# A change to a kernel

A Trainium2 kernel in raw Bass for eight cores. Each change is traced through the code before it is run; then its result is given, and at the end why.

## The inputs

From the reference program:

~~~python
kernel_name = 'mk_seq_preln_d2_jaxref_1024_8b3606'
~~~

The reference program's inputs, by name, type and shape, before any split over the cores:

~~~text
L0_attn_x: float32 [8, 2048, 1024]
L0_attn_Wq: float32 [1024, 1024]
L0_attn_bq: float32 [1024]
L0_attn_Wk: float32 [1024, 1024]
L0_attn_bk: float32 [1024]
L0_attn_Wv: float32 [1024, 1024]
L0_attn_bv: float32 [1024]
L0_attn_Wo: float32 [1024, 1024]
L0_attn_bo: float32 [1024]
L0_attn_decay_params: float32 [16, 2]
L0_attn_mix_weights: float32 [16, 2]
L0_ffn_weight: float32 [1024, 1024]
L0_ffn_bias: float32 [1024]
L1_attn_Wq: float32 [1024, 1024]
L1_attn_bq: float32 [1024]
L1_attn_Wk: float32 [1024, 1024]
L1_attn_bk: float32 [1024]
L1_attn_Wv: float32 [1024, 1024]
L1_attn_bv: float32 [1024]
L1_attn_Wo: float32 [1024, 1024]
L1_attn_bo: float32 [1024]
L1_attn_ln_gamma: float32 [1024]
L1_attn_ln_beta: float32 [1024]
L1_ffn_w_gate: float32 [2816, 1024]
L1_ffn_w_up: float32 [2816, 1024]
L1_ffn_w_down: float32 [1024, 2816]
~~~

## The kernel

This version passes the check below. Parts that the changes do not touch are left out, as marked.

~~~python
import numpy as np
import ml_dtypes
from contextlib import ExitStack
import concourse.bass as bass
import concourse.mybir as mybir
from concourse.bass_utils import run_bass_kernel_spmd
F32 = mybir.dt.float32
BF16 = mybir.dt.bfloat16
F16 = mybir.dt.float16
AF = mybir.ActivationFunctionType
ALU = mybir.AluOpType
AX = mybir.AxisListType
# ... lines 13 to 15 left out
NT = T // 128
# ... lines 17 to 24 left out
class Space:
    def __init__(self, nc, prefix, at):
        self.nc, self.prefix, self.at = nc, prefix, at
    def __call__(self, name, shape, dtype):
        size = int(np.prod(shape[1:])) * mybir.dt.size(dtype)
        t = self.nc.alloc_sbuf_tensor_at(self.prefix + name, shape, dtype, offset=self.at)
        self.at += (size + 31) // 32 * 32
        assert self.at <= SB_END, (self.prefix + name, self.at)
# ... lines 33 to 35 left out
        self.sem = nc.alloc_semaphore(name)
# ... lines 37 to 40 left out
class Common:
    def __init__(self, nc):
# ... lines 43 to 45 left out
        self.lst = sp("lst", [128, NT * 16], F32)
        self.bo = [sp(f"bo{i}", [1, D], BF16) for i in range(2)]
        sp.at = SB_LOW + 8192
# ... lines 49 to 52 left out
        self.rest = sp.at
# ... lines 54 to 60 left out
def layer_norm_stats(v, x, lst, c, bn, nbn, mean_var):
    for i in range(2):
        v.bn_stats(lst[:, c + 6 * i:c + 6 * i + 6], x[:, i * 512:(i + 1) * 512]).then_inc(bn, 1)
    v.wait_ge(bn, nbn)
    v.bn_aggr(lst[:, c + 12:c + 14], lst[:, c:c + 12]).then_inc(mean_var, 1)
FP8 = mybir.dt.float8e4
U16 = mybir.dt.uint16
ROUND = float(2 ** 22)
def block_scales(v, dv, xg, bm, nblk, qmax, eps):
    v.wait_ge(dv.sem, dv.n)
    v.tensor_reduce(bm[:, 0:nblk].unsqueeze(2), xg, AX.X, ALU.max,
# ... lines 72 to 74 left out
    v.tensor_scalar(bm[:, nblk:2 * nblk], bm[:, 0:nblk], 1.0 / qmax, eps,
                    ALU.mult, ALU.max).then_inc(dv.sem, dv.up())
    yield
    v.wait_ge(dv.sem, dv.n)
    v.reciprocal(bm[:, 2 * nblk:3 * nblk], bm[:, nblk:2 * nblk]).then_inc(dv.sem, dv.up())
    yield
def quant_fp6(v, dv, x_ap, out_ap, scr, nblk, done, blk=32):
    W = nblk * blk
    bm, q = scr["bm"], scr["q8"]
    xg = x_ap.rearrange("p (n i) -> p n i", i=blk)
    yield from block_scales(v, dv, xg, bm, nblk, 7.5, 1e-30)
    rb = bm[:, 2 * nblk:3 * nblk].unsqueeze(2).broadcast_to([128, nblk, blk])
    scb = bm[:, nblk:2 * nblk].unsqueeze(2).broadcast_to([128, nblk, blk])
    qg = q[:, 0:W].rearrange("p (n i) -> p n i", i=blk)
    v.wait_ge(dv.sem, dv.n)
    v.tensor_scalar_mul(bm[:, 2 * nblk:3 * nblk], bm[:, 2 * nblk:3 * nblk], 2.0 ** -6).then_inc(dv.sem, dv.up())
    yield
    v.tensor_scalar_mul(bm[:, nblk:2 * nblk], bm[:, nblk:2 * nblk], 2.0 ** 6).then_inc(dv.sem, dv.up())
    yield
    v.wait_ge(dv.sem, dv.n)
    v.tensor_tensor(qg, xg, rb, ALU.mult, saturate=False).then_inc(dv.sem, dv.up())
    yield
    v.wait_ge(dv.sem, dv.n)
    v.tensor_tensor(out_ap.rearrange("p (n i) -> p n i", i=blk), qg, scb, ALU.mult).then_inc(done, 1)
    yield
class Prep:
    def __init__(self, nc, nm, at, jobs, slab, quant, blk):
        sb = Space(nc, nm, at)
        self.units = [(w, s, c, s0, ww) for w, s, nch, width, ww in jobs
                      for c in range(nch) for s0 in range(0, width, ww)]
# ... lines 105 to 107 left out
        self.scr["bm"] = sb("bm", [128, 3 * slab // blk], F32)
# ... lines 109 to 143 left out
class Prep4:
    def __init__(self, nc, nm, at, jobs):
        sb = Space(nc, nm, at)
        self.units = [(w, s, c, s0, ww) for w, s, nch, width, ww in jobs
                      for c in range(nch) for s0 in range(0, width, ww)]
# ... lines 149 to 151 left out
        self.bm = [sb(f"bm{i}", [128, 192], F32) for i in range(2)]
# ... lines 153 to 156 left out
        self.step = [nc.alloc_semaphore(f"{nm}lane_steps{i}") for i in range(2)]
# ... lines 158 to 178 left out
    def lane(self, v, lane):
        for u in range(lane, len(self.units), 2):
            ww = self.units[u][4]
            nb, k, sem = ww // 16, 7 * (u // 2), self.step[lane]
            y, q, mag, bm, x = self.y[lane], self.q[lane], self.mag[lane], self.bm[lane], self.wch[u % 4]
# ... lines 184 to 188 left out
            v.tensor_reduce(bm[:, 0:nb].unsqueeze(2), xg, AX.X, ALU.max, apply_absolute_value=True).then_inc(sem, 1)
            yield
            v.wait_ge(sem, k + 1)
            v.tensor_scalar(bm[:, 64:64 + nb], bm[:, 0:nb], 1.0 / 6.0, 1e-12, ALU.mult, ALU.max).then_inc(sem, 1)
            yield
            v.wait_ge(sem, k + 2)
            v.reciprocal(bm[:, 128:128 + nb], bm[:, 64:64 + nb]).then_inc(sem, 1)
            yield
            v.wait_ge(sem, k + 3)
            v.tensor_tensor(yg, xg, bm[:, 128:128 + nb].unsqueeze(2).broadcast_to([128, nb, 16]), ALU.mult).then_inc(sem, 1)
# ... lines 199 to 204 left out
            v.scalar_tensor_tensor(out=y[:, 0:ww], in0=mag[:, 0:ww], scalar=1.5 * ROUND, in1=y[:, 0:ww],
                                   op0=ALU.max, op1=ALU.add).then_inc(sem, 1)
            yield
            v.wait_ge(sem, k + 6)
            v.scalar_tensor_tensor(out=q[:, 0:ww], in0=mag[:, 0:ww], scalar=1.5 * ROUND, in1=y[:, 0:ww],
                                   op0=ALU.max, op1=ALU.subtract).then_inc(sem, 1)
# ... lines 211 to 214 left out
            v.tensor_tensor(self.wqb[u % 4][:, 0:ww].rearrange("p (n i) -> p n i", i=16),
                            q[:, 0:ww].rearrange("p (n i) -> p n i", i=16),
                            bm[:, 64:64 + nb].unsqueeze(2).broadcast_to([128, nb, 16]), ALU.mult).then_inc(self.quantised, 1)
# ... lines 218 to 227 left out
def build_fused():
# ... lines 229 to 233 left out
    def attn_dram(layer, pre):
        d = {}
        for nm, shape in (("wqT", [D, D]), ("wkT", [D, D]), ("wvT", [D, D]),
                          ("woT", [D, D]), ("bq_pc", [128, NC]), ("bk_pc", [128, NC]),
                          ("bv_row", [1, D]), ("bo_row", [1, D])):
            d[nm] = nc.dram_tensor(pre + nm, shape, F32, kind="ExternalInput")
# ... lines 240 to 271 left out
def heads(nc, dv, pre, layer, cm, dram, x_d, prep):
    ctx = ExitStack()
    sb = Space(nc, pre, cm.rest)
    def ps(name, shape, dtype=F32):
        return ctx.enter_context(nc.psum_tensor(pre + name, shape, dtype))
    def sem(name):
        return nc.alloc_semaphore(pre + name)
    LAG = 3 if layer == 0 else 2
    NE, NM = LAG + 2, 3
# ... lines 281 to 285 left out
    if layer == 0:
        lst = sb("lst", [128, 2 * 16], F32)
# ... lines 288 to 293 left out
        xt = [a32[:, i * D:(i + 1) * D] for i in range(2)] + [qkb[j][1].bitcast(F32)[:, 0:D] for j in range(2)]
# ... lines 295 to 297 left out
        assert sb.at <= cm.wo_at
# ... lines 299 to 307 left out
    lnd, rc, at = sem("sums_log"), sem("recip"), sem("attn_written")
    if layer == 0:
        bv_in, wv_in, c_one, eye_in = sem("bv_in"), sem("wv_in"), sem("ones_set"), sem("eye_in")
        x_in = [sem(f"x_in{i}") for i in range(4)]
        bn, mv_s, ln_s, rstd_s, u_s = sem("bn"), sem("mean_var"), sem("ln_var"), sem("rstd"), sem("u_written")
        tr, cp = sem("transposed"), sem("u_fm_copied")
# ... lines 314 to 319 left out
    def gpsimd_heads(g):
# ... lines 321 to 323 left out
        for hp in range(NHP):
# ... lines 325 to 333 left out
            for j, src in enumerate((dram["wqT"], dram["wkT"])):
                g.dma_start(out=wqk[hp % 2][:, j * D:(j + 1) * D].rearrange("p (c f) -> p c f", c=NC),
                            in_=src.ap().rearrange("(c p) f -> p c f", p=128)
# ... lines 337 to 348 left out
    def sync_heads(sp):
        def load_x(t):
            if t >= 4:
                sp.wait_ge(u_s, t - 3)
            sp.dma_start(out=xt[t % 4], in_=x_d.ap()[t * 128:(t + 1) * 128, :]).then_inc(x_in[t % 4], 16)
        if layer == 0:
# ... lines 355 to 359 left out
            sp.dma_start(out=bvb, in_=dram["bv_row"].ap().broadcast_to([128, D])).then_inc(bv_in, 16)
            sp.dma_start(out=dist, in_=cm.dist.ap().broadcast_to([16, NG])).then_inc(dist_in, 16)
# ... lines 362 to 374 left out
    def vector_heads(v):
        def decays():
# ... lines 377 to 380 left out
            v.tensor_scalar(dm[:, 2:4], dm[:, 2:4], dm[:, 4:5], None, ALU.subtract).then_inc(mix_v, 1)
        def mix():
            v.wait_ge(mix_a, 2)
            v.tensor_reduce(dm[:, 5:6], dm[:, 2:4], AX.X, ALU.add).then_inc(mix_v, 1)
            v.wait_ge(mix_v, 4)
            v.reciprocal(dm[:, 6:7], dm[:, 5:6]).then_inc(mix_v, 1)
            v.wait_ge(mix_v, 5)
            v.tensor_scalar(dm[:, 2:4], dm[:, 2:4], dm[:, 6:7], 0.125, ALU.mult, ALU.mult).then_inc(mix_v, 1)
        def table(k):
            cw = min(1024, NG - 1024 * k)
            v.wait_ge(g_a, 2 * k + 2)
            v.tensor_tensor(gtab[:, 1024 * k:1024 * k + cw], gtmp[0][:, 0:cw], gtmp[1][:, 0:cw], ALU.add).then_inc(g_v, 1)
        def stats(t):
            v.wait_ge(x_in[t % 4], 16 * (t // 4 + 1))
            if t >= 2:
                v.wait_ge(u_s, t - 1)
            layer_norm_stats(v, xt[t % 4], lst, (t % 2) * 16, bn, 2 * t + 2, mv_s)
        def normalise(t):
            c0 = (t % 2) * 16
            v.wait_ge(rstd_s, t + 1)
            if t >= 2:
                v.wait_ge(tr, t - 1)
            v.tensor_scalar(ubf[t % 2], xt[t % 4], lst[:, c0 + 12:c0 + 13], lst[:, c0 + 14:c0 + 15],
                            ALU.subtract, ALU.mult).then_inc(u_s, 1)
        def v_copy(t):
# ... lines 406 to 408 left out
            v.tensor_tensor(v_all[:, t * D:(t + 1) * D], psS[t % 2][:], bvb, ALU.add).then_inc(ve, 1)
        if layer == 0:
# ... lines 411 to 413 left out
            stats(0)
            for t in range(NT):
                if t + 1 < NT:
                    stats(t + 1)
# ... lines 418 to 432 left out
        def weigh(b):
            v.wait_ge(rc, b + 1)
            v.tensor_mul(attn[:, (b // 4) * T + (b % 4) * 512:(b // 4) * T + (b % 4 + 1) * 512],
                         pA[b % 2][:], rec[:]).then_inc(at, 1)
        def qk_copy(i):
# ... lines 438 to 441 left out
            v.tensor_scalar(qkb[j][hp % 2][:, ts * 512:(ts + 1) * 512], pqk(i)[:],
                            (bq, bk)[j][:, hp:hp + 1], None, ALU.add).then_inc(qe, 1)
        if layer == 0:
            for g in range(NSTEP):
                hp, qb, kc = g // 64, g // 16 % 4, g % 16
                if g % 64 == 0:
                    v.wait_ge(em_in[hp % 2], 32 * (hp // 2 + 1))
                c0 = (T - 1) + qb * 512 - kc * 128
# ... lines 450 to 456 left out
                v.tensor_tensor(m3, p3, e3, ALU.mult).then_inc(mk, 1)
# ... lines 458 to 474 left out
    def scalar_heads(s):
        def rstd(t):
            c0 = (t % 2) * 16
            s.wait_ge(mv_s, t + 1)
            s.activation(out=lst[:, c0 + 15:c0 + 16], in_=lst[:, c0 + 13:c0 + 14], func=AF.Ln, bias=epsb[:, 0:1]).then_inc(ln_s, 1)
            s.wait_ge(ln_s, t + 1)
            s.activation(out=lst[:, c0 + 14:c0 + 15], in_=lst[:, c0 + 15:c0 + 16], func=AF.Exp,
                         scale=np.float32(-0.5)).then_inc(rstd_s, 1)
        def u_copy(t):
            s.wait_ge(tr, t + 1)
            s.activation(out=u_fm[:].rearrange("p (c w) -> p c w", c=NC)[:, :, t * 128:(t + 1) * 128],
                         in_=ptr[t % 2][:].rearrange("p (c w) -> p c w", c=NC), func=AF.Identity,
                         bias=np.float32(0.0)).then_inc(cp, 1)
        def qk_copy(i):
# ... lines 489 to 492 left out
            s.activation(out=qkb[j][hp % 2][:, ts * 512:(ts + 1) * 512], in_=pqk(i)[:], func=AF.Identity,
                         bias=(bq, bk)[j][:, hp:hp + 1]).then_inc(qe, 1)
        def table(k):
# ... lines 496 to 500 left out
            for n in range(2):
                s.activation(out=gtmp[n][:, 0:cw], in_=dist[:, 1024 * k:1024 * k + cw], func=AF.Exp, scale=dm[:, n:n + 1],
                             bias=dm[:, 2 + n:3 + n]).then_inc(g_a, 1)
        if layer == 0:
            s.wait_ge(c_one, 1)
            rstd(0)
            for t in range(NT):
                if t + 1 < NT:
                    rstd(t + 1)
# ... lines 510 to 524 left out
        def recip(b):
# ... lines 526 to 528 left out
            if b:
                s.wait_ge(at, b)
            s.activation(out=rec[:], in_=lsum[:], func=AF.Exp, scale=np.float32(-1.0)).then_inc(rc, 1)
        for g in range(NSTEP):
# ... lines 533 to 539 left out
            else:
                s.wait_ge(sc, g + 1)
                s.activation(out=ebf[g % NE][:], in_=psS[g % 2][:], func=AF.Exp,
                             scale=np.float32(0.125)).then_inc(ex, 1)
# ... lines 544 to 546 left out
    def tensor_heads(pe):
        def transposes(t):
# ... lines 549 to 555 left out
            inst.then_inc(tr, 1)
# ... lines 557 to 568 left out
        def qk_project(i, c):
            hp, (j, ts) = i // 8, GROUPS[i % 8]
            if c == 0:
# ... lines 572 to 575 left out
                elif i >= 2:
# ... lines 577 to 594 left out
        def scores(g):
            hp, qb, kc = g // 64, g // 16 % 4, g % 16
            qsl, ksl = slice(qb * 512, (qb + 1) * 512), slice(kc * 128, (kc + 1) * 128)
# ... lines 598 to 605 left out
        def weighted(g):
            hp, b, kc = g // 64, g // 16, g % 16
            vb = kc * D + hp * 128
            e, first, last = ebf[g % NE], kc == 0, kc == NT - 1
            pe.wait_ge(ex, g + 1)
            if first and b >= 2:
                pe.wait_ge(at, b - 1)
            pe.matmul(pA[b % 2][0:64, :], v_all[:, vb:vb + 64], e[:, 0:512], start=first, stop=last, tile_position=(0, 0))
            pe.matmul(pA[b % 2][64:128, :], v_all[:, vb + 64:vb + 128], e[:, 512:1024], start=first, stop=last,
# ... lines 615 to 617 left out
            pe.matmul(pB[0:64, :], ones[:, 0:64], e[:, 0:512], start=first, stop=last, tile_position=(0, 0))
            pe.matmul(pB[64:128, :], ones[:, 0:64], e[:, 512:1024], start=first, stop=last,
# ... lines 620 to 635 left out
def rows0(nc, cm, dA, dC, x_d, y_d, stg, fb_d):
    ctx = ExitStack()
    sb = Space(nc, "r0_", cm.rest)
    def ps(name, shape, dtype=F32):
        return ctx.enter_context(nc.psum_tensor("r0_" + name, shape, dtype))
    def sem(name):
        return nc.alloc_semaphore("r0_" + name)
# ... lines 643 to 647 left out
    lstb = cm.lst
    xt = [sb(f"xt{i}", [128, D], F32) for i in range(4)]
    u32 = sb("u32", [128, D], F32)
    q8, bm = sb("q8", [128, D], FP8), sb("bm", [128, 3 * 32], F32)
    xqb, xqT = [sb(f"xqb{i}", [128, D], BF16) for i in range(2)], [sb(f"xqT{i}", [128, D], BF16) for i in range(2)]
    ub = [sb(f"ub{i}", [128, D], BF16) for i in range(3)]
    assert sb.at <= cm.wo_at
# ... lines 655 to 658 left out
    om, oa, bna, mva, rsa, ua = sem("projected"), sem("added"), sem("bn"), sem("mean_var"), sem("rstd"), sem("u")
# ... lines 660 to 664 left out
    def sync_r0(sp):
        def load(t):
            if t >= 4:
                sp.wait_ge(st[t % 4], 16 * (t // 4))
            sp.dma_start(out=xt[t % 4][:], in_=x_d.ap()[t * 128:(t + 1) * 128, :]).then_inc(x_in[t % 4], 16)
# ... lines 670 to 674 left out
        sp.dma_start(out=bvb[:], in_=dC["bv_row"].ap().broadcast_to([128, D])).then_inc(bv_in, 16)
        for t in range(NT):
# ... lines 677 to 679 left out
            sp.dma_start(out=y_d.ap()[t * 128:(t + 1) * 128, :], in_=xt[t % 4][:]).then_inc(st[t % 4], 16)
# ... lines 681 to 684 left out
    def gpsimd_r0(g):
# ... lines 686 to 690 left out
        for hp in range(2):
            for j, src in enumerate((dC["wqT"], dC["wkT"])):
                g.dma_start(out=cm.wqk[hp][:, j * D:(j + 1) * D].rearrange("p (c f) -> p c f", c=NC),
                            in_=src.ap().rearrange("(c p) f -> p c f", p=128)
                            [:, :, hp * 128:(hp + 1) * 128]).then_inc(cm.qk_in[1][hp], 16)
    def vector_r0(v):
        def quant(t):
# ... lines 698 to 702 left out
            v.tensor_reduce(bm[:, 0:32].unsqueeze(2), u3, AX.X, ALU.max, apply_absolute_value=True).then_inc(q.sem, q.up())
            v.wait_ge(q.sem, q.n)
            v.tensor_scalar(bm[:, 32:64], bm[:, 0:32], 2.0 ** 6 / 7.5, 2.0 ** 6 * 1e-30, ALU.mult, ALU.max).then_inc(q.sem, q.up())
            v.wait_ge(q.sem, q.n)
            v.reciprocal(bm[:, 64:96], bm[:, 32:64]).then_inc(q.sem, q.up())
            v.wait_ge(q.sem, q.n)
            v.tensor_tensor(q3, u3, bm[:, 64:96].unsqueeze(2).broadcast_to([128, 32, 32]), ALU.mult,
# ... lines 710 to 713 left out
            v.tensor_tensor(xqb[t % 2][:].rearrange("p (n i) -> p n i", i=32), q3,
                            bm[:, 32:64].unsqueeze(2).broadcast_to([128, 32, 32]), ALU.mult).then_inc(xq, 1)
        for t in range(NT + 3):
            if t < NT:
                v.wait_ge(x_in[t % 4], 16 * (t // 4 + 1))
                v.wait_ge(om, t + 1)
                v.tensor_add(xt[t % 4][:], po[:], xt[t % 4][:]).then_inc(oa, 1)
# ... lines 721 to 723 left out
                layer_norm_stats(v, xt[t % 4], lsta, (t % 2) * 16, bna, 2 * t + 2, mva)
            if 3 <= t:
# ... lines 726 to 728 left out
                v.tensor_tensor(v_all[:, (t - 3) * D:(t - 2) * D], pv[:], bvb[:], ALU.add).then_inc(vc, 1)
            if t < NT:
                quant(t)
            if 1 <= t <= NT:
# ... lines 733 to 735 left out
                v.tensor_add(xt[k % 4][:], pf[:], xt[k % 4][:]).then_inc(fa, 1)
                v.wait_ge(fa, k + 1)
                layer_norm_stats(v, xt[k % 4], lstb, k * 16, bnb, 2 * k + 2, mvb)
    def scalar_r0(s):
        def rstd(lst, c, out):
            s.activation(out=lst[:, c:c + 1], in_=lst[:, c + 13:c + 14], func=AF.Ln, bias=cm.epsb[:, 0:1]).then_inc(small.sem, small.up())
            s.wait_ge(small.sem, small.n)
            s.activation(out=lst[:, c + 14:c + 15], in_=lst[:, c:c + 1], func=AF.Exp, scale=np.float32(-0.5)).then_inc(small.sem, small.up())
            s.activation(out=lst[:, c + 1:c + 2], in_=lst[:, c + 12:c + 13], func=AF.Copy, scale=np.float32(-1.0)).then_inc(small.sem, small.up())
            s.wait_ge(small.sem, small.n)
            s.activation(out=lst[:, c + 15:c + 16], in_=lst[:, c + 1:c + 2], func=AF.Copy, scale=lst[:, c + 14:c + 15]).then_inc(out, 1)
        for t in range(NT + 2):
            if t < NT:
                c = (t % 2) * 16
                s.wait_ge(mva, t + 1)
                rstd(lsta, c, rsa)
# ... lines 752 to 754 left out
                s.activation(out=u32[:], in_=xt[t % 4][:], func=AF.Identity, scale=lsta[:, c + 14:c + 15],
                             bias=lsta[:, c + 15:c + 16]).then_inc(ua, 1)
# ... lines 757 to 766 left out
            if 1 <= t <= NT:
                k, c = t - 1, (t - 1) * 16
                s.wait_ge(mvb, k + 1)
                rstd(lstb, c, rsb)
# ... lines 771 to 773 left out
                s.activation(out=ub[k % 3][:], in_=xt[k % 4][:], func=AF.Identity, scale=lstb[:, c + 14:c + 15],
                             bias=lstb[:, c + 15:c + 16]).then_inc(ubs, 1)
# ... lines 776 to 843 left out
def rows1(nc, cm, dram, x_d, y_d, stgs):
    ctx = ExitStack()
    sb = Space(nc, "r1_", SB_LOW + 8192 + NHP * T * 2 + NC * D * 2)
    def ps(name, shape, dtype=F32):
        return ctx.enter_context(nc.psum_tensor("r1_" + name, shape, dtype))
    def sem(name):
        return nc.alloc_semaphore("r1_" + name)
    attn, ones, wo, lst = cm.attn, cm.ones, cm.wo[1], cm.lst
    gb = sb("gb", [128, 2 * D], F32)
    xt = [sb(f"xt{i}", [128, D], F32) for i in range(3)]
# ... lines 854 to 857 left out
    first_down = -(-(sb.at - WD_AT) // (2 * D))
# ... lines 859 to 861 left out
    om, us, ya, bn, mv, ln, rs, zs, xb, xo = (sem("projected"), sem("u"), sem("y"), sem("bn"), sem("mean_var"),
                                              sem("ln_var"), sem("rstd"), sem("z"), sem("x_beta"), sem("x_next"))
    chunks = [(wgT, stgs[0], c, I_DIM) for c in range(NC)] + [(wuT, stgs[1], c, I_DIM) for c in range(NC)]
    chunks += [(wdT, stgs[2], c, D) for c in range(first_down, NI)]
    def sync_r1(sp):
        def load(t):
            if t >= 3:
                sp.wait_ge(st[t % 3], 16 * (t // 3))
            sp.dma_start(out=xt[t % 3][:], in_=x_d.ap()[t * 128:(t + 1) * 128, :]).then_inc(x_in[t % 3], 16)
# ... lines 871 to 873 left out
                         transpose=True).then_inc(cm.w_loaded, 16)
        load(0)
        sp.dma_start(out=gb[:], in_=dram["gb"].ap().broadcast_to([128, 2 * D])).then_inc(gb_in, 16)
        load(1)
        done = 0
        for t in range(NT):
            if t + 2 < NT:
                load(t + 2)
            while done < len(chunks) * (t + 1) // NT:
                weights(done)
                done += 1
            sp.wait_ge(xo, t + 1)
            sp.dma_start(out=y_d.ap()[t * 128:(t + 1) * 128, :], in_=xt[t % 3][:]).then_inc(st[t % 3], 16)
        for i in range(3):
            sp.wait_ge(st[i], 16 * len(range(i, NT, 3)))
    def gpsimd_r1(g):
        g.wait_ge(gb_in, 16)
        for t in range(NT):
            g.wait_ge(us, t + 1)
            g.tensor_tensor(xt[t % 3][:], xt[t % 3][:], gb[:, D:2 * D], ALU.add).then_inc(xb, 1)
    def vector_r1(v):
        def finish(t):
            c = (t % 2) * 16
            v.wait_ge(rs, t + 1)
            v.wait_ge(zs, t + 1)
            v.wait_ge(xb, t + 1)
            v.scalar_tensor_tensor(out=xt[t % 3][:], in0=yv[t % 2][:], scalar=lst2[:, c + 14:c + 15], in1=xt[t % 3][:],
                                   op0=ALU.mult, op1=ALU.add).then_inc(xo, 1)
        v.wait_ge(gb_in, 16)
        for t in range(NT):
            c = (t % 2) * 16
            v.wait_ge(us, t + 1)
            v.wait_ge(om, t + 1)
            v.tensor_add(yv[t % 2][:], po[t % 2][:], yv[t % 2][:]).then_inc(ya, 1)
            v.wait_ge(ya, t + 1)
            if t >= 2:
                v.wait_ge(xo, t - 1)
            layer_norm_stats(v, yv[t % 2], lst2, c, bn, 2 * t + 2, mv)
            if t:
                finish(t - 1)
            v.wait_ge(mv, t + 1)
            v.scalar_tensor_tensor(out=yv[t % 2][:], in0=yv[t % 2][:], scalar=lst2[:, c + 12:c + 13], in1=gb[:, 0:D],
                                   op0=ALU.subtract, op1=ALU.mult).then_inc(zs, 1)
        finish(NT - 1)
    def scalar_r1(s):
        def u(t):
            c = t * 16
            s.wait_ge(x_in[t % 3], 16 * (t // 3 + 1))
            if t >= 2:
                s.wait_ge(xo, t - 1)
            s.activation(out=yv[t % 2][:], in_=xt[t % 3][:], func=AF.Identity, scale=lst[:, c + 14:c + 15],
                         bias=lst[:, c + 15:c + 16]).then_inc(us, 1)
        u(0)
        for t in range(NT):
            c = (t % 2) * 16
            s.wait_ge(mv, t + 1)
            s.activation(out=lst2[:, c + 15:c + 16], in_=lst2[:, c + 13:c + 14], func=AF.Ln, bias=cm.epsb[:, 0:1]).then_inc(ln, 1)
            s.wait_ge(ln, t + 1)
            s.activation(out=lst2[:, c + 14:c + 15], in_=lst2[:, c + 15:c + 16], func=AF.Exp, scale=np.float32(-0.5)).then_inc(rs, 1)
            if t + 1 < NT:
                u(t + 1)
    def tensor_r1(pe):
        pe.wait_ge(cm.wo_in[1], 16)
        for t in range(NT):
            if t >= 2:
                pe.wait_ge(ya, t - 1)
            for fs in range(2):
                fsl = slice(fs * 512, (fs + 1) * 512)
                for g in range(NHP):
                    pe.matmul(po[t % 2][:, fsl], attn[:, g * T + t * 128:g * T + (t + 1) * 128],
                              wo[:, g * D + fs * 512:g * D + (fs + 1) * 512], start=(g == 0), stop=False)
                inst = pe.matmul(po[t % 2][:, fsl], ones[0:1, :], cm.bo[1][0:1, fsl], start=False, stop=True)
            inst.then_inc(om, 1)
    with nc.Block() as block:
        block.sync(sync_r1)
        block.gpsimd(gpsimd_r1)
        block.vector(vector_r1)
        block.scalar(scalar_r1)
        block.tensor(tensor_r1)
    ctx.close()
# ... lines 954 to 967 stand in the diff
        if m >= LT:
            groups.append(("h", (m - LT) // NK, (m - LT) % NK))
        if k in (4, 5) and t + 1 < NT:
            groups.append(("x", t + 1, k - 4))
    return pieces, {p: n for n, p in enumerate(pieces)}, {p: n for n, p in enumerate(groups)}
def ffn1(nc, cm, x_d, y_d, stg_d, weights):
    ctx = ExitStack()
    sb = Space(nc, "f1_", SB_LOW + 8192)
    def ps(name, shape, dtype=F32):
# ... lines 977 to 983 stand in the diff
    xt = [sb(f"xt{i}", [128, D], F32) for i in range(3)]
    src = [sb(f"src{i}", [128, 512], F32) for i in range(2)]
# ... lines 986 to 993 stand in the diff
    ptr = [ps(f"ptr{i}", [128, 1024], BF16) for i in range(2)]
    pg, pu = [ps(f"pg{i}", [128, 512]) for i in range(2)], [ps(f"pu{i}", [128, 512]) for i in range(2)]
    pd = ps("pd", [128, 1024])
    mh_set, wd_in = sem("mh_set"), sem("wd_in")
    x_in, st = [sem(f"x_in{i}") for i in range(3)], [sem(f"stored{i}") for i in range(3)]
    bn, mean_var, var, rstd = sem("bn"), sem("mean_var"), sem("var_eps"), sem("rstd")
    gm, um, sil = sem("gate"), sem("up"), sem("gate_silu")
    sw, rd, scl, rcp, ys = sem("src_written"), sem("block_max"), sem("scale"), sem("recip"), sem("scaled")
# ... lines 1002 to 1007 stand in the diff
    def load(sp, t):
        if t >= 3:
            sp.wait_ge(st[t % 3], 16 * (t // 3))
        sp.dma_start(out=xt[t % 3][:], in_=x_d.ap()[t * 128:(t + 1) * 128, :]).then_inc(x_in[t % 3], 16)
    def sync_f1(sp):
        load(sp, 0)
        load(sp, 1)
        for ic in range(first_down):
            sp.dma_start(out=wdT[:, ic * D:(ic + 1) * D], in_=stg_d.ap()[:, ic * 128:(ic + 1) * 128],
                         transpose=True).then_inc(wd_in, 16)
        for t in range(NT):
            if t + 2 < NT:
                load(sp, t + 2)
            sp.wait_ge(ad, t + 1)
            sp.dma_start(out=y_d.ap()[t * 128:(t + 1) * 128, :], in_=xt[t % 3][:]).then_inc(st[t % 3], 16)
# ... lines 1023 to 1040 stand in the diff
            v.bn_aggr(lst[:, c + 12:c + 14], lst[:, c:c + 12]).then_inc(mean_var, 1)
            v.wait_ge(mean_var, t + 1)
            v.tensor_scalar_add(lst[:, c + 14:c + 15], lst[:, c + 13:c + 14], LNEPS).then_inc(var, 1)
        def add(t):
            v.wait_ge(dn, NK * (t + 1))
            v.tensor_add(xt[t % 3][:], pd[:], xt[t % 3][:]).then_inc(ad, 1)
# ... lines 1047 to 1088 stand in the diff
            v.wait_ge(ab, n + 1)
            if n >= 1:
                v.wait_ge(nq, n)
            v.scalar_tensor_tensor(out=tv[:, 0:w], in0=av[n % 2][:, 0:w], scalar=1.5 * ROUND, in1=yv[n % 2][:, 0:w],
                                   op0=ALU.max, op1=ALU.add).then_inc(ts, 1)
# ... lines 1094 to 1140 stand in the diff
            w = width(pieces[n])
            s.wait_ge(ys, n + 1)
# ... lines 1143 to 1148 stand in the diff
            if t >= 2:
                s.wait_ge(um, NK * (t - 1))
            s.activation(out=xqT[t % 2][:, half * 512:(half + 1) * 512], in_=ptr[e % 2][:, 0:512], func=AF.Identity,
                         bias=np.float32(0.0)).then_inc(ev, 1)
        def copy_h(m):
            p = ("h", m // NK, m % NK)
            e, w = group[p], width(p)
            s.wait_ge(tr, e + 1)
            if m >= 3:
# ... lines 1158 to 1183 stand in the diff
        def transposes(p):
            e, n = group[p], at[p]
            pe.wait_ge(qs, n + 1)
            if e >= 2:
                pe.wait_ge(ev, e - 1)
            for c in range(width(p) // 128):
                inst = pe.transpose(ptr[e % 2][:, c * 128:(c + 1) * 128], qb[n % NQ][:, c * 128:(c + 1) * 128], eye[:])
            inst.then_inc(tr, 1)
        def gate_up(m):
            t, k = m // NK, m % NK
            i0, i1 = ISL[k]
            if k == 0:
                pe.wait_ge(ev, group[("x", t, 1)] + 1)
            if m >= 2:
                pe.wait_ge(sil, m - 1)
            for c in range(NC):
                inst = pe.matmul(pg[m % 2][:, 0:i1 - i0], xqT[t % 2][:, c * 128:(c + 1) * 128],
# ... lines 1201 to 1207 stand in the diff
            inst.then_inc(um, 1)
        def down(m):
            t, k = m // NK, m % NK
            i0, i1 = ISL[k]
            if m == 0:
                pe.wait_ge(wd_in, 16 * first_down)
            pe.wait_ge(ev, group[("h", t, k)] + 1)
            if k == 0 and t:
                pe.wait_ge(ad, t)
            for ic in range(i0 // 128, i1 // 128):
                for fs in range(2):
                    inst = pe.matmul(pd[:, fs * 512:(fs + 1) * 512], hqT[m % 3][:, ic * 128 - i0:ic * 128 - i0 + 128],
                                     wdT[:, ic * D + fs * 512:ic * D + (fs + 1) * 512],
                                     start=(ic == 0), stop=(ic == NI - 1))
            inst.then_inc(dn, 1)
        transposes(("x", 0, 0))
        transposes(("x", 0, 1))
        pe.wait_ge(cm.w_loaded, 16 * (2 * NC + NI - first_down))
        for m in range(NT * NK + LT + 1):
            t, k = m // NK, m % NK
            if t < NT:
                gate_up(m)
            if LT <= m < NT * NK + LT:
                transposes(("h", (m - LT) // NK, (m - LT) % NK))
            if k in (4, 5) and t + 1 < NT:
                transposes(("x", t + 1, k - 4))
            if m > LT:
                down(m - LT - 1)
    with nc.Block() as block:
        block.sync(sync_f1)
        block.gpsimd(gpsimd_f1)
        block.vector(vector_f1)
        block.scalar(scalar_f1)
        block.tensor(tensor_f1)
    ctx.close()
def _attn_host_inputs(Wq, bq, Wk, bk, Wv, bv, Wo, bo):
    d = {}
    d["wqT"] = np.ascontiguousarray(Wq.T)
    d["wkT"] = np.ascontiguousarray(Wk.T)
    d["wvT"] = np.ascontiguousarray(Wv.T)
    d["woT"] = np.ascontiguousarray(Wo.T)
    d["bq_pc"] = np.ascontiguousarray(bq.reshape(NC, 128).T)
    d["bk_pc"] = np.ascontiguousarray(bk.reshape(NC, 128).T)
    d["bv_row"] = np.ascontiguousarray(bv.reshape(1, D))
    d["bo_row"] = np.ascontiguousarray(bo.reshape(1, D))
    return d
_progs = {}
def _get_prog(name, builder):
    if name not in _progs:
        _progs[name] = builder()
    return _progs[name]
def kernel(L0_attn_x, L0_attn_Wq, L0_attn_bq, L0_attn_Wk, L0_attn_bk,
           L0_attn_Wv, L0_attn_bv, L0_attn_Wo, L0_attn_bo,
           L0_attn_decay_params, L0_attn_mix_weights,
           L0_ffn_weight, L0_ffn_bias,
           L1_attn_Wq, L1_attn_bq, L1_attn_Wk, L1_attn_bk, L1_attn_Wv,
           L1_attn_bv, L1_attn_Wo, L1_attn_bo, L1_attn_ln_gamma,
           L1_attn_ln_beta, L1_ffn_w_gate, L1_ffn_w_up, L1_ffn_w_down):
    ncore = 8
    f32 = np.float32
    x = np.ascontiguousarray(np.asarray(L0_attn_x, dtype=f32))
    cores = list(range(ncore))
    ins = {}
    for pre, args in (
            ("a0_", (L0_attn_Wq, L0_attn_bq, L0_attn_Wk, L0_attn_bk,
                     L0_attn_Wv, L0_attn_bv, L0_attn_Wo, L0_attn_bo)),
            ("a1_", (L1_attn_Wq, L1_attn_bq, L1_attn_Wk, L1_attn_bk,
                     L1_attn_Wv, L1_attn_bv, L1_attn_Wo, L1_attn_bo))):
        h = _attn_host_inputs(*[np.asarray(a, f32) for a in args])
        ins.update({pre + k: v for k, v in h.items()})
    ins["a0_dpmix"] = np.ascontiguousarray(np.concatenate(
        [np.asarray(L0_attn_decay_params, f32), np.asarray(L0_attn_mix_weights, f32)], axis=1))
    ins["a1_gb"] = np.ascontiguousarray(np.concatenate(
        [np.asarray(L1_attn_ln_gamma, f32),
         np.asarray(L1_attn_ln_beta, f32)]).reshape(1, 2 * D))
    ins["f0_w"] = np.ascontiguousarray(np.asarray(L0_ffn_weight, f32))
    ins["f0_b_row"] = np.ascontiguousarray(np.asarray(L0_ffn_bias, f32).reshape(1, D))
    ins["f1_wg"] = np.ascontiguousarray(np.asarray(L1_ffn_w_gate, f32))
    ins["f1_wu"] = np.ascontiguousarray(np.asarray(L1_ffn_w_up, f32))
    ins["f1_wd"] = np.ascontiguousarray(np.asarray(L1_ffn_w_down, f32))
# ... lines 1288 to 1293 left out
~~~

## The check

Each version is built for the chip and then run in the instruction-level simulator with its race detector on. The run must end, and the outputs must be finite and agree with the reference within bounds. A version can fail by a data race, a semaphore race, a deadlock, NaN or inf, wrong values, a read of memory that it has not written, or a refusal by the build. The simulator fills memory that was never written with NaN and refuses most reads of bytes that still belong to an earlier tile.

## Change 1, to the kernel above

~~~diff
--- before.py
+++ after.py
@@ -954,14 +954,14 @@
     return wdT, wgT, wuT, first_down
 ISL = [(k * 512, min((k + 1) * 512, I_DIM)) for k in range(6)]
 NK = len(ISL)
-LT = 3
+LT = 4
 def ffn1_order():
     pieces = [("x", 0, 0), ("x", 0, 1)]
     for t in range(NT):
         for k in range(NK):
             pieces.append(("h", t, k))
-            if k in (1, 2) and t + 1 < NT:
-                pieces.append(("x", t + 1, k - 1))
+            if k in (0, 2) and t + 1 < NT:
+                pieces.append(("x", t + 1, k // 2))
     groups = [("x", 0, 0), ("x", 0, 1)]
     for m in range(NT * NK + LT):
         t, k = m // NK, m % NK
@@ -977,7 +977,7 @@
         return ctx.enter_context(nc.psum_tensor("f1_" + name, shape, dtype))
     def sem(name):
         return nc.alloc_semaphore("f1_" + name)
-    NQ = 6
+    NQ = 8
     wdT, wgT, wuT, first_down = weights
     eye, mh = cm.eye, sb("mh", [128, 1], F32)
     lst = sb("lst", [128, 2 * 16], F32)
@@ -986,8 +986,8 @@
     sg = [sb(f"sg{i}", [128, 512], F32) for i in range(2)]
     yv = [sb(f"y{i}", [128, 512], F32) for i in range(2)]
     av = [sb(f"a{i}", [128, 512], BF16) for i in range(2)]
-    tv, qv = sb("t", [128, 512], F32), sb("q", [128, 512], BF16)
-    bm = [sb(f"bm{i}", [128, 96], F32) for i in range(2)]
+    tv, qv = sb("t", [128, 512], F32), [sb(f"q{i}", [128, 512], BF16) for i in range(2)]
+    bm = [sb(f"bm{i}", [128, 96], F32) for i in range(4)]
     qb = [sb(f"qb{i}", [128, 512], BF16) for i in range(NQ)]
     xqT = [sb(f"xqT{i}", [128, D], BF16) for i in range(2)]
     hqT = [sb(f"hqT{i}", [128, 512], BF16) for i in range(3)]
@@ -1002,6 +1002,7 @@
     ab, ts, nq, qs = sem("magnitude"), sem("summed"), sem("rounded"), sem("quantised")
     tr, ev = sem("transposed"), sem("transposes_copied")
     dn, ad = sem("down"), sem("added")
+    nmr, xs = sem("negative_mean_rstd"), sem("x_normalised")
     pieces, at, group = ffn1_order()
     def width(p):
         return 512 if p[0] == "x" else ISL[p[2]][1] - ISL[p[2]][0]
@@ -1023,18 +1024,40 @@
         for i in range(3):
             sp.wait_ge(st[i], 16 * len(range(i, NT, 3)))
     def gpsimd_f1(g):
-        g.memset(mh[:], -0.5).then_inc(mh_set, 1)
-        g.wait_ge(mh_set, 1)
-        for t in range(NT):
+        def rstd_mean(t):
             c = (t % 2) * 16
             g.wait_ge(var, t + 1)
             g.tensor_tensor(lst[:, c + 15:c + 16], lst[:, c + 14:c + 15], mh[:], ALU.pow).then_inc(rstd, 1)
+            g.wait_ge(rstd, t + 1)
+            g.tensor_scalar(lst[:, c + 14:c + 15], lst[:, c + 12:c + 13], lst[:, c + 15:c + 16], -1.0,
+                            ALU.mult, ALU.mult).then_inc(nmr, 1)
+        def out(n):
+            w = width(pieces[n])
+            g.wait_ge(nq, n + 1)
+            if n >= NQ:
+                g.wait_ge(tr, group[pieces[n - NQ]] + 1)
+            g.tensor_tensor(qb[n % NQ][:, 0:w].rearrange("p (b i) -> p b i", i=16),
+                            qv[n % 2][:, 0:w].rearrange("p (b i) -> p b i", i=16),
+                            bm[n % 4][:, 32:32 + w // 16].unsqueeze(2).broadcast_to([128, w // 16, 16]),
+                            ALU.mult).then_inc(qs, 1)
+        g.memset(mh[:], -0.5).then_inc(mh_set, 1)
+        g.wait_ge(mh_set, 1)
+        rstd_mean(0)
+        out(0)
+        out(1)
+        rstd_mean(1)
+        for n in range(2, len(pieces)):
+            if n + 2 < len(pieces):
+                what, t, k = pieces[n + 2]
+                if what == "h" and k == 0 and t + 1 < NT:
+                    rstd_mean(t + 1)
+            out(n)
     def vector_f1(v):
         def stats(t):
             c = (t % 2) * 16
             v.wait_ge(x_in[t % 3], 16 * (t // 3 + 1))
             if t >= 2:
-                v.wait_ge(sw, at[("x", t - 2, 1)] + 1)
+                v.wait_ge(xs, 2 * t - 2)
             for i in range(2):
                 v.bn_stats(lst[:, c + 6 * i:c + 6 * i + 6], xt[t % 3][:, i * 512:(i + 1) * 512]).then_inc(bn, 1)
             v.wait_ge(bn, 2 * t + 2)
@@ -1047,42 +1070,41 @@
         def front_source(n):
             what, t, k = pieces[n]
             w = width(pieces[n])
-            if n >= 2:
-                v.wait_ge(ys, n - 1)
-            if what == "x":
-                c = (t % 2) * 16
-                v.wait_ge(rstd, t + 1)
-                v.tensor_scalar(src[n % 2][:], xt[t % 3][:, k * 512:(k + 1) * 512], lst[:, c + 12:c + 13],
-                                lst[:, c + 15:c + 16], ALU.subtract, ALU.mult).then_inc(sw, 1)
-            else:
+            if what == "h":
                 m = NK * t + k
+                if n >= 2:
+                    v.wait_ge(ys, n - 1)
                 v.wait_ge(um, m + 1)
                 v.wait_ge(sil, m + 1)
                 v.tensor_tensor(src[n % 2][:, 0:w], pu[m % 2][:, 0:w], sg[m % 2][:, 0:w], ALU.mult).then_inc(sw, 1)
         def front_max(n):
+            what, t, k = pieces[n]
             w = width(pieces[n])
-            v.wait_ge(sw, n + 1)
-            if n >= 2:
-                v.wait_ge(qs, n - 1)
-            v.tensor_reduce(bm[n % 2][:, 0:w // 16].unsqueeze(2), src[n % 2][:, 0:w].rearrange("p (b i) -> p b i", i=16),
+            if what == "h":
+                v.wait_ge(sw, NK * t + k + 1)
+            else:
+                v.wait_ge(xs, 2 * t + k + 1)
+            if n >= 4:
+                v.wait_ge(qs, n - 3)
+            v.tensor_reduce(bm[n % 4][:, 0:w // 16].unsqueeze(2), src[n % 2][:, 0:w].rearrange("p (b i) -> p b i", i=16),
                             AX.X, ALU.max, apply_absolute_value=True).then_inc(rd, 1)
         def front_scale(n):
             nb = width(pieces[n]) // 16
             v.wait_ge(rd, n + 1)
-            v.tensor_scalar(bm[n % 2][:, 32:32 + nb], bm[n % 2][:, 0:nb], 1.0 / 6.0, 1e-12,
+            v.tensor_scalar(bm[n % 4][:, 32:32 + nb], bm[n % 4][:, 0:nb], 1.0 / 6.0, 1e-12,
                             ALU.mult, ALU.max).then_inc(scl, 1)
         def front_recip(n):
             nb = width(pieces[n]) // 16
             v.wait_ge(scl, n + 1)
-            v.reciprocal(bm[n % 2][:, 64:64 + nb], bm[n % 2][:, 32:32 + nb]).then_inc(rcp, 1)
-        def front_scaled(n):
+            v.reciprocal(bm[n % 4][:, 64:64 + nb], bm[n % 4][:, 32:32 + nb]).then_inc(rcp, 1)
+        def scaled(n):
             w = width(pieces[n])
             v.wait_ge(rcp, n + 1)
             if n >= 2:
                 v.wait_ge(ts, n - 1)
             v.tensor_tensor(yv[n % 2][:, 0:w].rearrange("p (b i) -> p b i", i=16),
                             src[n % 2][:, 0:w].rearrange("p (b i) -> p b i", i=16),
-                            bm[n % 2][:, 64:64 + w // 16].unsqueeze(2).broadcast_to([128, w // 16, 16]),
+                            bm[n % 4][:, 64:64 + w // 16].unsqueeze(2).broadcast_to([128, w // 16, 16]),
                             ALU.mult).then_inc(ys, 1)
         def back_sum(n):
             w = width(pieces[n])
@@ -1094,47 +1116,46 @@
         def back_round(n):
             w = width(pieces[n])
             v.wait_ge(ts, n + 1)
-            if n >= 1:
-                v.wait_ge(qs, n)
-            v.scalar_tensor_tensor(out=qv[:, 0:w], in0=av[n % 2][:, 0:w], scalar=1.5 * ROUND, in1=tv[:, 0:w],
+            if n >= 2:
+                v.wait_ge(qs, n - 1)
+            v.scalar_tensor_tensor(out=qv[n % 2][:, 0:w], in0=av[n % 2][:, 0:w], scalar=1.5 * ROUND, in1=tv[:, 0:w],
                                    op0=ALU.max, op1=ALU.subtract).then_inc(nq, 1)
-        def back_out(n):
-            w = width(pieces[n])
-            v.wait_ge(nq, n + 1)
-            if n >= NQ:
-                v.wait_ge(tr, group[pieces[n - NQ]] + 1)
-            v.tensor_tensor(qb[n % NQ][:, 0:w].rearrange("p (b i) -> p b i", i=16),
-                            qv[:, 0:w].rearrange("p (b i) -> p b i", i=16),
-                            bm[n % 2][:, 32:32 + w // 16].unsqueeze(2).broadcast_to([128, w // 16, 16]),
-                            ALU.mult).then_inc(qs, 1)
+        N = len(pieces)
         stats(0)
-        for n in range(len(pieces) + 1):
-            last = n == len(pieces)
-            if n == 2:
-                back_sum(1)
-                back_round(1)
-                back_out(1)
-            if not last:
-                front_source(n)
-            if n and n != 2:
+        front_max(0)
+        front_max(1)
+        for step in (front_scale, front_recip, scaled):
+            step(0)
+            step(1)
+        for n in range(2):
+            back_sum(n)
+            back_round(n)
+        stats(1)
+        front_source(2)
+        front_max(2)
+        front_scale(2)
+        front_recip(2)
+        front_source(3)
+        front_max(3)
+        for n in range(2, N + 1):
+            if n < N:
+                scaled(n)
+            if n > 2:
                 back_sum(n - 1)
-            if not last:
-                front_max(n)
-            if n and n != 2:
+            if n + 1 < N:
+                front_scale(n + 1)
+            if n > 2:
                 back_round(n - 1)
-            if not last:
-                front_scale(n)
-            if n and n != 2:
-                back_out(n - 1)
-            if last:
-                break
-            front_recip(n)
-            what, t, k = pieces[n]
-            if what == "h" and k == 0 and t + 1 < NT:
-                stats(t + 1)
-            if what == "h" and k == LT and t:
-                add(t - 1)
-            front_scaled(n)
+            if n + 1 < N:
+                front_recip(n + 1)
+            if n + 2 < N:
+                what, t, k = pieces[n + 2]
+                if what == "h" and k == 0 and t + 1 < NT:
+                    stats(t + 1)
+                if what == "h" and k == LT + 1 and t:
+                    add(t - 1)
+                front_source(n + 2)
+                front_max(n + 2)
         add(NT - 1)
     def scalar_f1(s):
         def magnitude(n):
@@ -1143,6 +1164,21 @@
             if n >= 2:
                 s.wait_ge(nq, n - 1)
             s.activation(out=av[n % 2][:, 0:w], in_=yv[n % 2][:, 0:w], func=AF.Abs, scale=np.float32(ROUND)).then_inc(ab, 1)
+        def silu(m):
+            t, k = m // NK, m % NK
+            w = ISL[k][1] - ISL[k][0]
+            s.wait_ge(gm, m + 1)
+            if m >= 2:
+                s.wait_ge(sw, m - 1)
+            s.activation(out=sg[m % 2][:, 0:w], in_=pg[m % 2][:, 0:w], func=AF.Silu).then_inc(sil, 1)
+        def x_source(n):
+            what, t, k = pieces[n]
+            c = (t % 2) * 16
+            if n >= 2:
+                s.wait_ge(ys, n - 1)
+            s.wait_ge(nmr, t + 1)
+            s.activation(out=src[n % 2][:], in_=xt[t % 3][:, k * 512:(k + 1) * 512], func=AF.Identity,
+                         scale=lst[:, c + 15:c + 16], bias=lst[:, c + 14:c + 15]).then_inc(xs, 1)
         def copy_x(t, half):
             e = group[("x", t, half)]
             s.wait_ge(tr, e + 1)
@@ -1158,26 +1194,27 @@
                 s.wait_ge(dn, m - 2)
             s.activation(out=hqT[m % 3][:, 0:w], in_=ptr[e % 2][:, 0:w], func=AF.Identity,
                          bias=np.float32(0.0)).then_inc(ev, 1)
-        for n, (what, t, k) in enumerate(pieces):
-            m = NK * t + k
-            w = width(pieces[n])
-            if what == "h":
-                s.wait_ge(gm, m + 1)
-                if m >= 2:
-                    s.wait_ge(sw, at[("h", (m - 2) // NK, (m - 2) % NK)] + 1)
-                s.activation(out=sg[m % 2][:, 0:w], in_=pg[m % 2][:, 0:w], func=AF.Silu).then_inc(sil, 1)
-            if n and n != 2:
-                magnitude(n - 1)
-            if what == "h":
-                if m >= LT:
-                    copy_h(m - LT)
-                if k in (4, 5) and t + 1 < NT:
-                    copy_x(t + 1, k - 4)
-            elif n == 1:
-                magnitude(1)
-                copy_x(0, 0)
-                copy_x(0, 1)
-        magnitude(len(pieces) - 1)
+        x_source(0)
+        x_source(1)
+        magnitude(0)
+        magnitude(1)
+        copy_x(0, 0)
+        copy_x(0, 1)
+        silu(0)
+        x_source(3)
+        for n in range(2, len(pieces)):
+            magnitude(n)
+            if n + 2 < len(pieces):
+                what, t, k = pieces[n + 2]
+                if what == "x":
+                    x_source(n + 2)
+                else:
+                    m = NK * t + k
+                    silu(m)
+                    if m >= LT:
+                        copy_h(m - LT)
+                    if k in (4, 5) and t + 1 < NT:
+                        copy_x(t + 1, k - 4)
         for m in range(NT * NK - LT, NT * NK):
             copy_h(m)
     def tensor_f1(pe):
@@ -1201,7 +1238,7 @@
                                  wgT[:, c * I_DIM + i0:c * I_DIM + i1], start=(c == 0), stop=(c == NC - 1))
             inst.then_inc(gm, 1)
             if m >= 2:
-                pe.wait_ge(sw, at[("h", (m - 2) // NK, (m - 2) % NK)] + 1)
+                pe.wait_ge(sw, m - 1)
             for c in range(NC):
                 inst = pe.matmul(pu[m % 2][:, 0:i1 - i0], xqT[t % 2][:, c * 128:(c + 1) * 128],
                                  wuT[:, c * I_DIM + i0:c * I_DIM + i1], start=(c == 0), stop=(c == NC - 1))
~~~

### Trace

1. The diff, hunk by hunk.
- `LT = 4`; the x pieces of tile t+1 follow h pieces k=0 and k=2.
- `NQ = 8`; `qv` becomes two buffers, `bm` four, and every `bm` index becomes n%4.
- New semaphores `nmr` and `xs`.
- `gpsimd_f1` gains `rstd_mean` and `out`; `back_out` leaves the vector queue.
- `stats` waits on `xs`; `front_source` handles only h; `sw` counts only h pieces.
- The vector loop is re-pipelined, with `add` at k == LT+1.
- Scalar gains `silu` and `x_source` and a new order; PE's `pu` wait becomes `sw, m - 1`.

2. Piece numbers. With NT=16 (four 512-wide query blocks give T=2048) and NK=6, pieces are 0 x00, 1 x01, 2 h00, 3 x10, 4 h01, 5 h02, 6 x11, 7 h03, 8 h04, 9 h05, 10 h10, 11 x20. In general h(t,0)=2+8t, x(t+1,0)=3+8t, x(t+1,1)=6+8t, h(t,5)=9+8t. The last tile has no x, so h(15,k)=122+k and N=128.

3. Do groups, PE transposes and scalar copies share one order? Groups: 0 x00, 1 x01, 2 h00 (m=4), 3 x10, 4 h01 (m=5), 5 x11, 6 h02. PE emits `transposes(("h", ...))` and then x inside each m, so the same. Scalar at n=6 (piece 8, m=4) does silu(4), copy_h(0), copy_x(1,0); at n=7 copy_h(1), copy_x(1,1). The last loop copies h 92 to 95, matching PE steps 96 to 99. `tr` and `ev` counts therefore name the right groups.

4. Is the layer-norm state correct? `rstd_mean` waits `var, t + 1`, writes c+15 by pow, waits `rstd, t + 1`, then writes c+14 = mean·rstd·(-1). The overwritten variance was already read by the pow. `x_source` waits `nmr, t + 1` and forms x·rstd − mean·rstd, the old value apart from rounding. The pointer scalar and both tensors are fp32 SBUF, with no PSUM on GpSimd. The load of `xt` is ordered through x_in, var and nmr.

5. Can stats(t) overwrite `lst` too early? It waits `xs, 2 * t - 2`, which means both x sources of tiles 0..t−2. For t=2 that is 2. Both GpSimd instructions of t−2 precede those reads, so c..c+15 is free.

6. Source slots. x_source(3) writes src[1] after `ys` 2, when scaled(1) is done; the earlier reduce precedes it through rd, scl, rcp. front_source(4) waits ys 3. front_max(3) waits xs 3, front_max(6) xs 4, and front_max(4) sw 2 (NK·0+1+1). Each count has one producer engine, issuing in that order, so no foreign increment meets a wait.

7. `bm[n % 4]`: front_max(n) waits `qs, n - 3`, so out(n−4), the last reader, is done; front_max(4) waits 1. Columns 32 and 64 follow through rd and scl. `qv[n % 2]`: back_round(n) waits qs n−1, so out(n−2) is done. `tv` remains single, and `if n >= 1: v.wait_ge(nq, n)` closes it. `yv` closes through `ts, n - 1`, which also implies magnitude(n−2); `av` closes through `nq, n - 1`.

8. `out` reads bf16 qv and fp32 bm columns 32.., writing bf16 qb, all in SBUF; nq n+1 implies the scale was written. qb slot 2 is reused at n=10 and waits for group 2's transpose. In a middle trip, out(17+8t) waits for h(t,5), transposed at PE step 6t+9, after gate_up(6t+9), which needs front_source of piece 12+8t. That is issued in vector iteration 10+8t, well before back_round(17+8t). No cycle arises there.

9. PE buffers. `sw, m - 1` before writing pu[m%2] means h sources 0..m−2 are done. pg closes by `sil, m - 1`, sg by silu's `sw, m - 1`. hqT[m%3]: copy_h(m) waits dn m−2, and down(m−3) is at PE step m+2 against the transpose at m+4. xqT keeps its `um` wait. The PSUM allocation is unchanged at 8 banks, and reuse is ordered before another engine enters each bank.

10. Start-up deadlock? Vector stats(0), GpSimd rstd_mean(0), scalar x_source(0),(1), vector through scaled(1), magnitude(0),(1), back rounds, out(0),(1), PE transposes, copies, gate_up(0), silu(0), front_source(2). Meanwhile vector does stats(1) before blocking on sil, so rstd_mean(1) and then x_source(3) can run, and front_max(3) proceeds. Iteration 2 issues scaled(2); scalar then does magnitude(2), silu(1), which front_source(4) needs. The start drains.

11. Middle deadlock? Iteration 8 runs back_round(7), then stats(2). GpSimd passes out(7) with nq 8, then rstd_mean(2) gets var 3, then out(8) waits nq 9 from iteration 9. Scalar n=9 does x_source(11), needing nmr 3, before front_max(11) in iteration 9.
copy_x(1,1) at scalar n=7 needs out(6), hence back_round(6) in iteration 7, which needs only magnitude(6) and earlier qs. Vector then blocks on silu(5), which scalar issues before that copy.

12. add(t−1) sits before front_source(9+8t) and waits dn 6t. down(6t−1) is at PE step 6t+4, behind gate_up(6t+4) (sw 6t+3, source h(t,2)) and transposes of pieces 2+8t and 3+8t. All are produced before iteration 7+8t. down(6t) waits `ad, t` one step later, behind gate_up(6t+5), so silu(6t+5) is not held by it.
Load(t+1) needs add(t−2), issued at h(t−1,5), just before stats(t+1) at h(t,0). That also closes.

13. Tail. Iteration 125 does add(14): dn 90, down(89) at step 94, needing out(122), with back_round(122) in iteration 123. Iteration 128 rounds piece 127, which magnitude(127) feeds. Scalar then copies 92..95 and add(15) gets dn 96.

14. Space. Bytes per partition: mh 32, lst 128, xt 12288, src 4096, sg 4096, yv 4096, av 2048, tv 2048, qv 2048, bm 1536, qb 8192, xqT 4096, hqT 3072, total 47776, up 3840. The old attn and wo region that rows1 skips is 8·2048·2 + 8·1024·2 = 49152, so the buffers stay inside it. Where WD_AT and the gate and up weights begin is in lines left out; an overlap there would be a race with no shown assertion. Two extra semaphores also count toward the 256 that the Trainium skill states for a core; the total is not printed.

15. Weighing. No printed wait is short and no wait cycle appears. The riskiest new access is GpSimd reading `bm[n % 4]` and `qv[n % 2]` while vector runs ahead, closed by `v.wait_ge(qs, n - 3)` and `v.wait_ge(qs, n - 1)`. The remaining doubt is the unseen weight base. The forecast is a pass.

Verdict before the run: it passes the check (chance of passing: 85 in 100).

### Result

The version passed the check. It also gave the right result on a Trainium2 chip.

## Why change 1 passed

A near version deadlocked:

~~~text
DeadlockException: Deadlock detected!
simulate(): machine quiescent with 5 timeline(s) still parked — deadlock:
  Core 0: DVE waits for ACT, ACT waits for DVE.
  Core 0: DVE is stuck at I-21518 (EventSemaphore, just before kernel.py:1086): f1_x_normalised (Sem248) is 2 and must be >= 3. ACT I-24084 (Activation, kernel.py:1177) would add 1, but comes 16 instructions after I-24068, where ACT is stuck; 28 more instructions would add to it.
[cut]
~~~

From that version to this one:

~~~diff
--- before.py
+++ after.py
@@ -1044,5 +1044,8 @@
         g.wait_ge(mh_set, 1)
         rstd_mean(0)
-        for n in range(len(pieces)):
+        out(0)
+        out(1)
+        rstd_mean(1)
+        for n in range(2, len(pieces)):
             if n + 2 < len(pieces):
                 what, t, k = pieces[n + 2]
@@ -1199,5 +1202,5 @@
         copy_x(0, 1)
         silu(0)
-        silu(1)
+        x_source(3)
         for n in range(2, len(pieces)):
             magnitude(n)
~~~

The easiest place to break is piece 3, `("x", 1, 0)`. The scalar loop starts with `for n in range(2, len(pieces))` and looks only at `pieces[n + 2]`, so it takes up no piece before 4, and its first `x_source` is for piece 6. Piece 3 therefore has to be sourced in the prologue, and `x_source(3)` after `silu(0)` does that. With `x_source(0)` and `x_source(1)`, `xs` reaches 3 before the loop.

The vector prologue issues `front_max(3)`, whose wait for t=1, k=0 is `v.wait_ge(xs, 2 * t + k + 1)`, that is 3. It stands before `scaled(2)`. Scalar's `magnitude(2)` waits `ys` 3, which only `scaled(2)` supplies.

The near version has `silu(1)` there instead. The message says `f1_x_normalised` "is 2 and must be >= 3", with DVE and ACT waiting for each other. ACT is stuck at the `ys` wait of `magnitude(2)`: counted from there through `silu(1)`, `magnitude(3)`, `silu(2)` and `magnitude(4)`, the activation of `x_source(6)` is 16 instructions later, as the message says, and the other 28 are the x pieces after it. The GpSimd lines of the repair only move `out(0)` and `out(1)` ahead of `rstd_mean(1)`; in both orders `rstd_mean(1)` needs only `stats(1)`, so they do not bear on this hang. The loop would also have issued `silu(1)` a second time.

The deciding rule comes from the code and the message: an in-order queue must not put the only producer of a count behind a wait that depends on that count's consumer. The result includes a correct run on a chip.

The trace in hindsight. The forecast was right. Step 10 decided it: it put stats(1) before vector blocks, then "x_source(3) can run, and front_max(3) proceeds", which is the exact spot where the near version hangs. Steps 11 to 13 close the middle and the tail, and their counts hold when recounted: 128 pieces, `dn` 90, `down(89)` at PE step 94. Step 14's sum of 47776 bytes and growth of 3840 also hold.



Step 14 left the weight base open because its lines are not printed. The build, the race detector and the chip run settle that doubt and the semaphore total. Step 15 named the `bm` and `qv` reuse as riskiest; its two waits do close that, though the near failure lay in the prologue.

To carry over. When a loop over pieces is re-pipelined to look two pieces ahead, list for each queue which pieces the prologue issues and which the loop issues, and check that every piece is produced once, before any wait on that queue that needs its consumer.
